# A change to a kernel

A Trainium2 kernel in raw Bass. Each change is traced through the code before it is run; then its result is given, and at the end why.

## The inputs

From the reference program:

~~~python
kernel_name = 'mk_early_fusion_embed_d1_tok_img768_r4_2b1ecd'
~~~

The reference program's inputs, by name, type and shape:

~~~text
x: float32 [64, 3, 224, 224]
x_txt: int32 [64, 32]
L0_tok_ln_gamma: float32 [3840]
L0_tok_ln_beta: float32 [3840]
L0_tok_W: float32 [3840, 192]
L0_tok_b: float32 [192]
L0_txt_tok_table: float32 [50257, 192]
L0_txt_pos_table: float32 [16, 192]
L0_txt_carry_W: float32 [192, 192]
L0_attn_Wqkv_w: float32 [576, 192]
L0_attn_Wqkv_b: float32 [576]
L0_attn_Wproj_w: float32 [192, 192]
L0_attn_Wproj_b: float32 [192]
L0_ffn_w1: float32 [768, 192]
L0_ffn_g1: float32 [192]
L0_ffn_w2: float32 [192, 768]
L0_ffn_g2: float32 [768]
~~~

## The kernel

This version passes the check below. Parts that the changes do not touch are left out, as marked.

~~~python
from contextlib import ExitStack
import concourse.bass as bass
from concourse import mybir
F32 = mybir.dt.float32
BF16 = mybir.dt.bfloat16
F16 = mybir.dt.float16
I32 = mybir.dt.int32
ALU = mybir.AluOpType
ACT = mybir.ActivationFunctionType
AX_X = mybir.AxisListType.X
IMAGES, CH, SIDE, PATCH = 64, 3, 224, 16
GRID = SIDE // PATCH
IMG_TOK, TXT_TOK, DIM = GRID * GRID, 32, 192
TOK = IMG_TOK + TXT_TOK
SHIFTS = 5
PATCH_DIM = PATCH * PATCH * SHIFTS * CH
HEADS, HD = 12, 16
HIDDEN = 4 * DIM
BASE = 16
ROWS_A = 8
TA = ROWS_A * GRID
TBI = IMG_TOK - TA
TB = TOK - TA
HALF = DIM // 2
GROUPS, PER = 3, 4
OFFS = PATCH // 2 + 1
LO, HI = CH * (PATCH + 2), 64 + CH * (PATCH + 2)
SK = TOK + TB
NCH = HIDDEN // 128
MAGIC16 = 1536.0
MAGIC32 = 12582912.0
NEG = -4.0e10
EPS_LN, EPS_RMS = 1e-5, 1e-6
READY1, READY2 = 40, 56
N_W = HIDDEN * DIM
MULT = 2 * OFFS
C_F32 = 128 + 128 + MULT + 128 + 1
PAIR = 2
STEPS = HEADS // PAIR
Q_SPAN = 32768.0
C_SEL = GROUPS * TB
C_MASK = C_SEL + TB
DENS = GROUPS * TOK
SPREAD = 18
def build(nc, x, x_txt, gamma, beta, tok_w, tok_b, table, pos, carry, qkv_w, qkv_b,
          proj_w, proj_b, w1, g1, w2, g2, cf, cb, out):
    ctx = ExitStack()
    with ctx:
        def sb(name, shape, dt=F32):
            return ctx.enter_context(nc.sbuf_tensor(name, shape, dt))
        def sem(name):
            return ctx.enter_context(nc.semaphore(name))
        h_all = sb("h_all", [128, 2 * IMAGES * DIM])
        xpix = [sb(f"xpix{i}", [128, GRID * SIDE]) for i in range(2)]
        side = [sb(f"side{i}", [128, IMG_TOK]) for i in range(2)]
        w_eff = sb("w_eff", [128, OFFS, DIM + 1])
        xsq = sb("xsq", [128, OFFS, IMG_TOK])
# ... lines 58 to 62 left out
        mult, mult_root = consts[:, 256:256 + OFFS], consts[:, 256 + OFFS:256 + MULT]
# ... lines 64 to 80 left out
        step1 = sb("step1", [128, IMAGES * 2])
        scale1 = sb("scale1", [128, IMAGES * 2])
        tok_t = sb("tok_t", [128, 2, DIM])
        xn = sb("xn", [128, 2, DIM])
        xnT = sb("xnT", [128, 2, TOK])
        wq_pad = sb("wq_pad", [128, 2, GROUPS, 128])
        bias_q = sb("bias_q", [128, DIM])
        fold = sb("fold", [128, PER * HD], F16)
        wp_pad = sb("wp_pad", [128, GROUPS, DIM])
        q_hi = [sb(f"q_hi{i}", [128, GROUPS, TOK], F16) for i in range(2)]
        q_lo = [sb(f"q_lo{i}", [128, GROUPS, TOK], F16) for i in range(2)]
        q_mix = [sb(f"q_mix{i}", [128, GROUPS, TOK], F16) for i in range(2)]
        vaug = sb("vaug", [128, 2, HEADS, 32])
# ... lines 94 to 96 left out
        rden = sb("rden", [128, GROUPS, TOK])
        aT = sb("aT", [128, GROUPS, TOK])
        den = sb("den", [PER * SPREAD, DENS // SPREAD])
        den_inv = sb("den_inv", [PER * SPREAD, DENS // SPREAD])
        den_rows = nc.dram_tensor("den_rows", (PER * SPREAD, DENS // SPREAD), F32, kind="Internal").ap()
# ... lines 102 to 112 left out
        def part(base, lo, n):
            return base[:, lo:lo + n]
        W_ALL = PATCH * DIM
# ... lines 116 to 120 left out
        w2n = part(h_all, 22656, 2 * HIDDEN)
        xsq_f = xsq[:, :, :].rearrange("p o t -> p (o t)")
        smallw = part(xsq_f, 0, 6 * DIM).rearrange("p (k d) -> p k d", d=DIM)
        carryT = part(xsq_f, 1152, 2 * DIM).rearrange("p (c k) -> p c k", c=2)
# ... lines 125 to 127 left out
        posn = part(o_f, 110, DIM)
        posT = part(o_f, 302, 4).rearrange("p (c k) -> p c k", c=2)
        posTr = part(o_f, 306, 256).rearrange("p (c k) -> p c k", c=2)
        rden_f = rden[:, :, :].rearrange("p g k -> p (g k)")
        rowb = part(rden_f, 0, 2 * DIM)
        posr = part(rden_f, 384, DIM)
        cb_f = part(xpix[1][:, :], 0, C_MASK)
        wq16_1 = part(xpix[1][:, :], 0, 576).bitcast(F16).rearrange("p (k d) -> p k d", d=DIM)
        wq16_2 = part(xpix[1][:, :], 576, 768).bitcast(F16).rearrange("p (k d) -> p k d", d=HIDDEN)
        wrnd = part(xpix[1][:, :], 1344, 1536)
        probs_f = probs[:, :, :, :].rearrange("p a b c -> p (a b c)")
        N_G = IMAGES * TXT_TOK // 128
        gath = part(probs_f, 0, N_G * DIM).rearrange("p (g d) -> p g d", d=DIM)
        wpn = part(probs_f, N_G * DIM, 2 * GROUPS * 128).rearrange("p (c g k) -> p c g k", c=2, g=GROUPS)
        gel = part(probs_f, 0, 4 * HIDDEN).rearrange("p (b t d) -> p b t d", b=2, t=2)
        q2 = part(probs_f, 4 * HIDDEN, HIDDEN).bitcast(F16).rearrange("p (t d) -> p t d", t=2)
        y = part(xpix[0][:, :], 0, 2 * DIM).rearrange("p (t d) -> p t d", t=2)
        v1 = sb("v1", [128, 2, DIM])
        q1 = part(xpix[0][:, :], 768, DIM).bitcast(F16).rearrange("p (t d) -> p t d", t=2)
        q1T = part(xpix[0][:, :], 960, 2 * TB).bitcast(F16).rearrange("p (t c k) -> p t c k", t=2, c=2)
        q2T = part(xpix[0][:, :], 1192, NCH * TB).bitcast(F16).rearrange("p (t c k) -> p t c k", t=2, c=NCH)
        v2 = part(xpix[1][:, :], 0, 4 * HIDDEN).rearrange("p (b t d) -> p b t d", b=2, t=2)
        gsq = xsq[:, :, :].rearrange("p o t -> p (o t)")[:, 0:2 * HIDDEN].rearrange("p (t d) -> p t d", t=2)
        ps = ctx.enter_context(nc.psum_tensor("ps", [128, 8, 512], F32))
        ps_tok = [ps[:, 0, 0:DIM + 1], ps[:, 0, 256:256 + DIM + 1]]
# ... lines 153 to 155 left out
        def bank16(b, n, dt):
            return ps[:, b, 0:n // 2].bitcast(dt)
# ... lines 158 to 171 left out
        s_zero = sem("buffers_filled")
        s_vset = sem("vector_setup_step")
        s_tset = sem("tensor_setup_step")
        s_pad = sem("pixels_cleared")
        s_x = [sem(f"pixels_loaded{i}") for i in range(2)]
        s_side = sem("side_pixels_ready")
        s_sq = sem("squares_ready")
        s_ssq = sem("squares_added")
        s_stat = sem("patch_stats_ready")
        s_statrd = sem("patch_stats_read")
        s_front = sem("patch_products_ready")
        s_tokrd = sem("patch_products_read")
        s_fvar = sem("patch_variance_ready")
        s_frstd = sem("patch_rstd_ready")
        s_vc = sem("vector_chain")
        s_lvar = sem("ln1_variance_ready")
        s_lrstd = sem("ln1_rstd_ready")
# ... lines 189 to 238 left out
        PAIRS = IMAGES // 2
        XDMA = 10
        MXR = 3
        OCS = 2
        V_FRONT = 5
        COLSUM = 11
        V_SETUP, T_SETUP = 73, 9
        W_LOADS = [3, 3, 3, 6, 6]
        S1_ROUNDS = [(0, 0, 3), (1, 0, 2), (1, 2, 3)]
        def after(eng, s, value):
            if not (isinstance(value, int) and value <= 0):
                eng.wait_ge(s, value)
        def apart(eng):
            eng.sem_inc(s_apart[eng], 1)
        def hcols(n, tile):
            return bass.ds(n * (2 * DIM) + tile * DIM, DIM)
        @block.sync
        def _(sp):
# ... lines 257 to 264 left out
            def rows_of(s, c):
                if s < 3:
                    return [(0, PATCH, PATCH * c)]
                if s == 3:
                    return [(1, PATCH, PATCH * c), (0, 1, 48 + c)]
                return [(0, PATCH - 1, PATCH * c + 1), (PATCH - 1, PATCH, 51 + c)]
            def load_shift(s):
                for c in range(CH):
                    for a, b, p in rows_of(s, c):
                        sp.dma_start(wraw[s][p:p + b - a, :, :], w5[a:b, :, s, c, :]).then_inc(s_wsrc[s], 16)
# ... lines 275 to 303 left out
            sp.wait_ge(s_zero, 5)
            sp.dma_start(bias_q[HALF:HALF + 1, :], qkv_b[0:DIM].rearrange("(a d) -> a d", a=1)).then_inc(s_setw, 16)
            for g in range(GROUPS):
                lo = PER * HD * g
# ... lines 308 to 313 left out
            def load_pixels(n, par):
                buf = xpix[par][:, :].rearrange("p (h w) -> p h w", h=GRID)
                rows = x[bass.ds(n, 1)].rearrange("a c (h i) w -> (a c) i h w", i=PATCH)
                for first, col in ((0, 0), (64, 1)):
                    for c in range(CH):
                        sp.dma_start(buf[first + PATCH * c:first + PATCH * (c + 1), :, 0:SIDE - col],
                                     rows[c][:, :, col:]).then_inc(s_x[par], 16)
                    sp.dma_start(buf[first + 48:first + 51, 1:GRID, 0:SIDE - col],
                                 rows[:, PATCH - 1, 0:GRID - 1, col:]).then_inc(s_x[par], 16)
                    sp.dma_start(buf[first + 51:first + 54, 0:GRID - 1, 0:SIDE - col],
                                 rows[:, 0, 1:GRID, col:]).then_inc(s_x[par], 16)
            sp.wait_ge(s_pad, 3)
            load_pixels(0, 0)
            sp.wait_ge(s_vset, V_SETUP)
            for k in range(4):
                dst = h_all[TBI:TB, :].rearrange("p (g k t d) -> p g k t d", k=4, t=2, d=DIM)[:, :, k, 1, :]
                sp.dma_start(dst, gath[32 * k:32 * k + 32, :, :]).then_inc(s_text, 16)
            sp.wait_ge(s_pad, 4)
            load_pixels(1, 1)
            def next_pixels(m, par):
                sp.wait_ge(s_front, m + 1)
                sp.wait_ge(s_sq, m + 1)
                load_pixels(m + 2, par)
            def turn_denominators(n):
                sp.wait_ge(s_oc, OCS * (n + 1))
                for j in range(PER):
                    row = 32 * j + HD
                    sp.dma_start(den[SPREAD * j:SPREAD * (j + 1), :],
                                 o_sb[row:row + 1, :, :].rearrange("p g k -> p (g k)")
                                 .rearrange("p (s k) -> p s k", s=SPREAD)).then_inc(s_den, 16)
                sp.wait_ge(s_rc, n + 1)
                sp.dma_start(den_rows, den_inv[:, :]).then_inc(s_row, 16)
                sp.wait_ge(s_row, 16 * (n + 1))
                after(sp, s_at, n)
                for j in range(PER):
                    src = den_rows[SPREAD * j:SPREAD * (j + 1), :].rearrange("s k -> (s k)")
                    sp.dma_start(rden[32 * j:32 * j + 32, :, :].rearrange("p g k -> p (g k)"),
                                 src.partition_broadcast(32)).then_inc(s_sh, 16)
            next_pixels(0, 0)
            next_pixels(1, 1)
            next_pixels(2, 0)
            def step_images(n, par, old=True, load=True):
                if old:
                    turn_denominators(n)
                if load:
                    next_pixels(n + 3, par)
# ... lines 360 to 373 left out
        N_SETW = 2 + 6 + 1 + 1 + 2 + 1 + 3 + 2
        N_GAM = sum(W_LOADS)
        @block.gpsimd
        def _(pool):
# ... lines 378 to 382 left out
            for g in range(N_G):
                nc.gpsimd.indirect_dma_start(out=gath[:, g, :], out_offset=None, in_=table,
                                             in_offset=bass.IndirectOffsetOnAxis(ap=idx[:, g:g + 1], axis=0)
                                             ).then_inc(s_gath, 16)
            def sides(m, par, count):
                pool.wait_ge(s_x[par], 16 * XDMA * count)
                edge = [t.rearrange("p (h w) -> p h w", h=GRID) for t in (side[par][:, :], xpix[par][:, :])]
                src = edge[1][:, :, PATCH - 1:SIDE - 1:PATCH]
                after(pool, s_lrstd, m - 1)
                apart(pool)
                nc.gpsimd.tensor_copy(edge[0][0:LO, :, 1:GRID], src[0:LO]).then_inc(s_side, 1)
                pool.wait_ge(s_side, 2 * m + 1)
                apart(pool)
                nc.gpsimd.tensor_copy(edge[0][64:HI, :, 0:GRID - 1], src[64:HI]).then_inc(s_side, 1)
                pool.wait_ge(s_side, 2 * m + 2)
            def add_squares(m):
                pool.wait_ge(s_sq, m + 1)
                after(pool, s_stat, m)
                for k, (out_, a, b) in enumerate(((xsq[0:HI, 0:4, :], xsq[0:HI, 0:4, :], xsq[0:HI, 4:8, :]),
                                                  (xsq[0:HI, 0:2, :], xsq[0:HI, 0:2, :], xsq[0:HI, 2:4, :]),
                                                  (xsq[0:HI, 0, :], xsq[0:HI, 0, :], xsq[0:HI, 1, :]),
                                                  (ssq_sb[0:HI, :], xsq[0:HI, 0, :], xsq[0:HI, 8, :]))):
                    nc.gpsimd.tensor_tensor(out_, a, b, ALU.add).then_inc(s_ssq, 1)
                    pool.wait_ge(s_ssq, 4 * m + k + 1)
            def patch_roots(m):
                pool.wait_ge(s_fvar, m + 1)
                nc.gpsimd.tensor_tensor(front_st[:, 8:10], front_st[:, 6:8], expo[:, 0:2],
                                        ALU.pow).then_inc(s_frstd, 1)
            def norm_roots(m):
                pool.wait_ge(s_lvar, m + 1)
                nc.gpsimd.tensor_tensor(ln_st[:, 18:20], ln_st[:, 16:18], expo[:, 0:2],
                                        ALU.pow).then_inc(s_lrstd, 1)
            def row_roots(m):
                pool.wait_ge(s_var2, m + 1)
                nc.gpsimd.tensor_tensor(rms[:, bass.ds(m * 2, 2)], ln_st[:, 32:34], expo[:, 0:2],
                                        ALU.pow).then_inc(s_rms, 1)
            zero = pool.to_reg(0.0)
            def clear_later(n, g):
                for e in range(2):
                    pool.wait_ge(s_p, STEPS * n + 2 * g + e + 1)
                    apart(pool)
                    both = probs[0:TB, g, 2 * e:2 * e + 2, 0:2 * TB].rearrange("p j (a k) -> p j a k", a=2)
                    nc.gpsimd.affine_select(both, both, [[0, 2], [0, 2], [1, TB]], ALU.is_ge, zero, base=0,
                                            channel_multiplier=-1).then_inc(s_causal, 1)
# ... lines 427 to 429 left out
            pool.wait_ge(s_tset, T_SETUP)
            nc.gpsimd.memset(xpix[1][:, :], 0.0).then_inc(s_pad, 1)
            pool.wait_ge(s_pad, 4)
            add_squares(0)
            def step_images(n, par, count, prev=True, old=True, newer=True, newest=True):
                if newer:
                    patch_roots(n + 2)
                if old:
                    clear_later(n, 0)
                if newest:
                    sides(n + 3, par, count)
                if old:
                    clear_later(n, 1)
                if newer:
                    norm_roots(n + 2)
                if old:
                    clear_later(n, 2)
                if prev:
                    row_roots(n - 2)
                if newest:
                    add_squares(n + 3)
# ... lines 451 to 463 left out
            def weight(n, b):
                after(pool, f_q2[0], n - 1)
                after(pool, f_q2[1], n - 1)
                for tile, P in enumerate((TA, TB)):
                    pool.wait_ge(f_g, 2 * n + tile + 1)
                    for lo in range(0, HIDDEN, HIDDEN // 4):
                        cols = slice(lo, lo + HIDDEN // 4)
                        last = nc.gpsimd.tensor_tensor(v2[0:P, b, tile, cols], gel[0:P, b, tile, cols],
                                                       g2_b[0:P, cols], ALU.mult)
                    last.then_inc(f_v2, 1)
            def gelu_roots(n, b):
                pool.wait_ge(f_ssq, 2 * n + 2)
                apart(pool)
                nc.gpsimd.tensor_scalar(ff_st[:, b, 18:20], gel_sum[:, b, :], EPS_RMS, None,
                                        ALU.add).then_inc(f_var, 1)
                pool.wait_ge(f_var, n + 1)
                nc.gpsimd.tensor_tensor(ff_st[:, b, 20:22], ff_st[:, b, 18:20], expo[:, 0:2],
                                        ALU.pow).then_inc(f_r1, 1)
# ... lines 482 to 490 left out
        def _(dve):
            V = nc.vector
            steps = [0]
            def step(ins):
                steps[0] += 1
                ins.then_inc(s_vset, 1)
                dve.wait_ge(s_vset, steps[0])
# ... lines 498 to 518 left out
            IN = CH * PATCH
# ... lines 520 to 607 left out
            def link(ins):
                links[0] += 1
                ins.then_inc(s_vc, 1)
                dve.wait_ge(s_vc, links[1] + links[0])
            def front(m, sums_read, rows_done, before_norm):
                dve.wait_ge(s_front, m + 1)
                dve.wait_ge(s_stat, m + 1)
                for tile, P in enumerate((TA, TBI)):
# ... lines 616 to 622 left out
                link(V.tensor_tensor(front_st[:, 4:6], front_st[:, 2:4], front_st[:, 4:6], ALU.subtract))
                V.tensor_scalar(front_st[:, 6:8], front_st[:, 4:6], EPS_LN, None, ALU.max).then_inc(s_fvar, 1)
                for tile, P in enumerate((TA, TBI)):
                    last = V.scalar_tensor_tensor(tok_t[0:P, tile, :], cs[0:P, :], front_st[0:P, tile:tile + 1],
# ... lines 627 to 643 left out
                link(last)
                V.tensor_scalar(ln_st[:, 16:18], ln_st[:, 13:16:2], EPS_LN, None, ALU.add).then_inc(s_lvar, 1)
                before_norm()
                dve.wait_ge(s_lrstd, m + 1)
# ... lines 648 to 654 left out
            def split_queries(m, b):
                dve.wait_ge(s_q, m + 1)
                V.scalar_tensor_tensor(q_mix[b][:, :, :], q_hi[b][:, :, :], low_rows, ps_q, ALU.mult,
                                       ALU.add).then_inc(s_mix, 1)
                V.tensor_tensor(q_lo[b][:, :, :], ps_q, q_hi[b][:, :, :], ALU.subtract).then_inc(s_lo, 1)
            def maxima(n, r):
                t, g0, g1 = S1_ROUNDS[r]
                k = (TA, TOK)[t]
                if r == 0:
                    after(dve, s_mt, n)
                dve.wait_ge(s_s1, MXR * n + r + 1)
                dst = nmax[0:TB, t, :].rearrange("p (j s) -> p j s", j=PER)[:, :, g0:g1]
                src = ps[0:TB, 4:4 + PER, 0:(g1 - g0) * k].rearrange("p b (g k) -> p b g k", k=k)
                V.tensor_reduce(dst, src, AX_X, ALU.max, negate=True).then_inc(s_mx, 1)
            def invert(n):
                dve.wait_ge(s_den, 16 * PER * (n + 1))
                V.reciprocal(den_inv[:, :], den[:, :]).then_inc(s_rc, 1)
            def normalise(n):
                dve.wait_ge(s_sh, 16 * PER * (n + 1))
                after(dve, s_z, n)
                V.tensor_tensor(aT[:, :, :], o_sb[:, :, :], rden[:, :, :], ALU.mult).then_inc(s_at, 1)
            def add_attention(n):
                dve.wait_ge(s_z, n + 1)
                for tile, P in enumerate((TA, TB)):
                    rows = h_all[0:P, hcols(n, tile)]
                    last = V.tensor_tensor(rows, ps[0:P, 1, tile * 256:tile * 256 + DIM], rows, ALU.add)
                last.then_inc(s_h2, 1)
            def measure(n):
                def chain(ins, k):
                    ins.then_inc(s_mean2, 1)
                    dve.wait_ge(s_mean2, n * 3 + k)
# ... lines 686 to 706 left out
                last.then_inc(s_peak, 1)
            def step_images(n, b, prev=True, old=True, new=True, newer=True):
                def weigh():
                    if prev:
                        normalise(n - 1)
                def split():
                    if new:
                        split_queries(n + 1, b)
                def add():
                    if prev:
                        add_attention(n - 1)
                if newer:
                    links[:] = [0, (n + 2) * V_FRONT]
                    front(n + 2, weigh, split, add)
                else:
                    weigh()
                    split()
                    add()
                if new:
                    maxima(n + 1, 0)
                    maxima(n + 1, 1)
                if old:
                    invert(n)
                if new:
                    maxima(n + 1, 2)
                if prev:
                    measure(n - 1)
# ... lines 734 to 755 left out
            F_LINKS = 4
            flinks = [0, None]
            def flink(ins):
                flinks[0] += 1
                ins.then_inc(f_vc, 1)
                dve.wait_ge(f_vc, flinks[1] + flinks[0])
            def centre(n):
                after(dve, f_q1, n)
                for tile, P in enumerate((TA, TB)):
                    ins = V.scalar_tensor_tensor(v1[0:P, tile, :], h_all[0:P, hcols(n, tile)],
                                                 mean2[0:P, bass.ds(n * 2 + tile, 1)], g1_b[0:P, :],
                                                 ALU.subtract, ALU.mult)
                ins.then_inc(f_v1, 1)
            def quantise_first(n):
                dve.wait_ge(f_v1, n + 1)
                after(dve, f_t1, n)
                for tile, P in enumerate((TA, TB)):
                    ins = V.scalar_tensor_tensor(q1[0:P, tile, :], v1[0:P, tile, :],
                                                 scale1[0:P, bass.ds(n * 2 + tile, 1)],
                                                 magic[0:P, :].to_broadcast([P, DIM]), ALU.mult, ALU.add)
                ins.then_inc(f_q1, 1)
            def final(n, b):
                dve.wait_ge(f_m2, n + 1)
                after(dve, f_out, 32 * n)
                for tile, P in enumerate((TA, TB)):
                    end = V.scalar_tensor_tensor(y[0:P, tile, :], ps[0:P, 1, tile * 256:tile * 256 + DIM],
                                                 ff_st[0:P, b, 42 + tile:43 + tile], h_all[0:P, hcols(n, tile)],
                                                 ALU.mult, ALU.add)
                end.then_inc(f_y, 1)
            def peaks(n, b):
                dve.wait_ge(f_v2, 2 * n + 2)
                for tile, P in enumerate((TA, TB)):
                    ins = V.tensor_reduce(ff_st[0:P, b, 26 + tile:27 + tile], v2[0:P, b, tile, :], AX_X, ALU.max,
                                          apply_absolute_value=True)
                flinks[:] = [0, n * F_LINKS]
                flink(ins)
            def second_scales(n, b):
                st = ff_st[:, b, :]
                after(dve, f_q2[0], n - 1)
                dve.wait_ge(f_r1, n + 1)
                flink(V.scalar_tensor_tensor(st[:, 28:30], st[:, 20:22], 1.0, st[:, 26:28], ALU.mult, ALU.mult))
                flink(V.scalar_tensor_tensor(st[:, 28:30], st[:, 28:30], 1e-5, unit, ALU.max, ALU.mult))
                flink(V.reciprocal(st[:, 32:34], st[:, 28:30]))
                assert flinks[0] == F_LINKS
                V.scalar_tensor_tensor(st[:, 42:44], st[:, 28:30], isw[:, 5:6], unit, ALU.mult, ALU.mult)
                V.scalar_tensor_tensor(st[:, 38:40], st[:, 32:34], 127.0, st[:, 20:22],
                                       ALU.mult, ALU.mult).then_inc(f_sc, 1)
            def quantise_second(n, b):
                dve.wait_ge(f_sc, n + 1)
                after(dve, f_t2, n)
                V.scalar_tensor_tensor(q2[0:TB, 1, :], v2[0:TB, b, 1, :], ff_st[0:TB, b, 39:40],
                                       magic[0:TB, :].to_broadcast([TB, HIDDEN]), ALU.mult,
                                       ALU.add).then_inc(f_q2[1], 1)
            def ffn_step(i, b, new=True, mid=True, last_=True):
                if new:
                    centre(i + 1)
                if last_:
                    final(i - 3, 1 - b)
                if mid:
                    peaks(i - 1, 1 - b)
                if new:
                    quantise_first(i + 1)
                if mid:
                    second_scales(i - 1, 1 - b)
                    quantise_second(i - 1, 1 - b)
# ... lines 821 to 825 left out
            ffn_step(3, 1)
            with dve.Fori(2, PAIRS - 1) as t:
                for b in range(2):
                    ffn_step(2 * t + b, b)
            ffn_step(IMAGES - 2, 0)
            ffn_step(IMAGES - 1, 1, new=False)
            ffn_step(IMAGES, 0, new=False)
            ffn_step(IMAGES + 1, 1, new=False, mid=False)
            ffn_step(IMAGES + 2, 0, new=False, mid=False)
        @block.scalar
        def _(act):
            A = nc.scalar.activation
            def edge_squares(m, par, count):
                act.wait_ge(s_x[par], 16 * XDMA * count)
                after(act, s_ssq, 4 * m)
                act.wait_ge(s_side, 2 * (m + 1))
                pixels = xpix[par][0:HI, :].rearrange("p (t m e) -> p e m t", m=8, e=2)[:, 0]
                for o in (0, 7):
                    A(xsq[0:HI, o, :], pixels[:, o, :], ACT.Square, scale=mult_root[0:HI, o:o + 1])
                A(xsq[0:HI, 8, :], side[par][0:HI, :], ACT.Square, scale=mult_root[0:HI, 8:9])
            def inner_squares(m, par):
                pixels = xpix[par][0:HI, :].rearrange("p (t m e) -> p e m t", m=8, e=2)[:, 0]
                A(xsq[0:HI, 1:7, :], pixels[:, 1:7, :], ACT.Square, scale=mult_root[0:HI, 1:2]).then_inc(s_sq, 1)
            def exps(n, g):
                act.wait_ge(s_s2, GROUPS * n + g + 1)
                after(act, s_o, GROUPS * n)
                for e in range(2):
                    A(probs[0:TB, g, 2 * e:2 * e + 2, :], ps[0:TB, 4 + 2 * e:6 + 2 * e, 0:SK], ACT.Exp,
                      scale=isw[0:TB, 7:8]).then_inc(s_p, 1)
            def copy_turned(m):
                act.wait_ge(s_xt, m + 1)
                after(act, s_qp, m)
                A(xnT[0:HALF, :, :], ps[0:HALF, 1, 0:2 * TOK].rearrange("p (c k) -> p c k", c=2),
                  ACT.Copy).then_inc(s_xts, 1)
            def copy_attended(n, lo, hi):
                act.wait_ge(s_o, GROUPS * n + hi)
                after(act, s_at, n)
                A(o_sb[:, lo:hi, :], ps_o[:, lo:hi, :], ACT.Copy).then_inc(s_oc, 1)
            def high_queries(m, b):
                act.wait_ge(s_qp, m + 1)
                A(q_hi[b][:, :, :], ps_q, ACT.Copy).then_inc(s_q, 1)
            def copy_values(m):
                act.wait_ge(s_vp, m + 1)
                after(act, s_o, GROUPS * m)
                A(vaug[0:TB, :, :, 0:HD],
                  ps[0:TB, 1, :].rearrange("p (t d) -> p t d", t=2)[:, :, 0:DIM]
                  .rearrange("p t (h d) -> p t h d", d=HD), ACT.Copy, scale=isw[0:TB, 8:9]).then_inc(s_v, 1)
            def copy_maxima(m):
                act.wait_ge(s_mt, m + 1)
                after(act, s_s2, GROUPS * m)
                A(aux[:, :], bank16(1, SK, BF16), ACT.Copy).then_inc(s_aux, 1)
            def step_images(n, b, par, count, old=True, new=True, newer=True, newest=True):
                if old:
                    exps(n, 0)
                if new:
                    high_queries(n + 1, b)
                if old:
                    exps(n, 1)
                    exps(n, 2)
                if old:
                    copy_attended(n, 0, 2)
                if newest:
                    edge_squares(n + 3, par, count)
                if old:
                    copy_attended(n, 2, 3)
                if newer:
                    copy_turned(n + 2)
                if newest:
                    inner_squares(n + 3, par)
                if new:
                    copy_values(n + 1)
                    copy_maxima(n + 1)
            act.wait_ge(s_gam, 16 * N_GAM)
            for s in (1, 2):
                act.wait_ge(s_wsrc[s], 16 * W_LOADS[s])
                for j in range(PATCH):
                    last = A(wraw[s][0:CH * PATCH, j, :], wraw[s][0:CH * PATCH, j, :], ACT.Copy,
                             scale=gam_s[0:CH * PATCH, s, j:j + 1])
                last.then_inc(s_wact, 1)
            act.wait_ge(s_ffw, 48)
            act.wait_ge(s_vset, COLSUM)
            spare = ps[:, 1:4, :].rearrange("p b k -> p (b k)")
            A(spare[:, 0:NCH * DIM], w1n, ACT.Abs, accum_out=colsum[:, 0:1]).then_inc(s_abs, 1)
            act.wait_ge(s_abs, 1)
            A(spare[0:HALF, 0:2 * HIDDEN], w2n[0:HALF], ACT.Abs, accum_out=colsum[0:HALF, 1:2]).then_inc(s_abs, 1)
            act.wait_ge(s_vset, V_SETUP)
            edge_squares(0, 0, 1)
            inner_squares(0, 0)
            step_images(-2, 1, 1, 1, old=False, new=False)
            step_images(-1, 0, 0, 2, old=False)
            step_images(0, 1, 1, 2)
            step_images(1, 0, 0, 3)
            with act.Fori(1, PAIRS - 2) as t:
                for par in range(2):
                    step_images(2 * t + par, 1 - par, 1 - par, t + 2 + par)
            step_images(IMAGES - 4, 1, 1, PAIRS)
            step_images(IMAGES - 3, 0, 0, None, newest=False)
            step_images(IMAGES - 2, 1, 1, None, newer=False, newest=False)
            step_images(IMAGES - 1, 0, 0, None, new=False, newer=False, newest=False)
            def quantise(n, b):
                act.wait_ge(f_sc, n + 1)
                after(act, f_t2, n)
                A(q2[0:TA, 0, :], v2[0:TA, b, 0, :], ACT.Copy, bias=MAGIC16,
                  scale=ff_st[0:TA, b, 38:39]).then_inc(f_q2[0], 1)
            def ffn_step(i, b, new=True, mid=True):
                m, j = i + 1, i - 1
                if new:
                    act.wait_ge(f_t1, m + 1)
                    after(act, f_m1, 2 * m)
                    for tile, P in enumerate((TA, TB)):
                        src = bank16(0, 4 * TB, F16).rearrange("p (t c k) -> p t c k", t=2, c=2)
                        ins = A(q1T[0:HALF, tile, :, 0:P], src[0:HALF, tile, :, 0:P], ACT.Copy, bias=-MAGIC16)
                    ins.then_inc(f_t1s, 1)
                if mid:
                    quantise(j, 1 - b)
                if new:
                    after(act, f_v2, 2 * m - 2)
                    for tile, P in enumerate((TA, TB)):
                        act.wait_ge(f_m1, 2 * m + tile + 1)
                        A(gel[0:P, 1 - b, tile, :].rearrange("p (c d) -> p c d", c=2),
                          ps[0:P, 2 + 2 * tile:4 + 2 * tile, 0:HIDDEN // 2], ACT.Gelu,
                          scale=step1[0:P, bass.ds(m * 2 + tile, 1)]).then_inc(f_g, 1)
                if mid:
                    act.wait_ge(f_t2, j + 1)
# ... lines 950 to 954 left out
                if new:
                    after(act, f_r1, m - 1)
                    for tile, P in enumerate((TA, TB)):
                        act.wait_ge(f_g, 2 * m + tile + 1)
                        A(gsq[0:P, tile, :], gel[0:P, 1 - b, tile, :], ACT.Square, scale=HIDDEN ** -0.5,
                          accum_out=gel_sum[0:P, 1 - b, tile:tile + 1]).then_inc(f_ssq, 1)
            act.wait_ge(f_sc1, 1)
# ... lines 962 to 966 left out
            ffn_step(3, 1)
            with act.Fori(2, PAIRS - 1) as t:
                for b in range(2):
                    ffn_step(2 * t + b, b)
            ffn_step(IMAGES - 2, 0)
            ffn_step(IMAGES - 1, 1, new=False)
            ffn_step(IMAGES, 0, new=False)
        @block.tensor
        def _(pe):
            MM, TR = nc.tensor.matmul, nc.tensor.transpose
            def patches(m, par, count, first, end):
                if first == 0:
                    pe.wait_ge(s_x[par], 16 * XDMA * count)
                    pe.wait_ge(s_side, 2 * (m + 1))
                    after(pe, s_tokrd, m)
                for i in range(first, end):
                    tile, o = i // OFFS, i % OFFS
                    lo, P = ((0, TA), (TA, TBI))[tile]
                    if o < 8:
                        src = xpix[par][0:HI, :].rearrange("p (t k) -> p t k", k=PATCH)[:, lo:lo + P, 2 * o]
                    else:
                        src = side[par][0:HI, lo:lo + P]
                    last = MM(ps_tok[tile][0:P, :], src, w_eff[0:HI, o, :], start=(o == 0), stop=(o == OFFS - 1))
                if end == 2 * OFFS:
                    last.then_inc(s_front, 1)
            pe.wait_ge(s_bw, 32)
            for k in range(30):
                last = MM(ps[0:1, 5, 256:256 + DIM], beta_n[:, k:k + 1], wnat[:, k, :], start=(k == 0), stop=(k == 29))
            last.then_inc(s_beta, 1)
            pe.wait_ge(s_abs, 2)
            pe.wait_ge(s_vset, READY1)
            MM(ps[:, 7, 0:3], ones[:, :], colsum[:, :], start=True, stop=True).then_inc(s_tset, 1)
            for k, bank in ((0, 2), (2, 3)):
                for c in range(2):
# ... lines 1001 to 1004 left out
            for g in range(GROUPS):
                for r in range(2):
                    lo = (g % 2) * DIM + r * HALF
                    last = TR(ps[:, 4 + g // 2, lo:lo + HALF], wpn[0:HALF, r, g, :], ident[0:HALF, 0:HALF])
            last.then_inc(s_tset, 1)
            pe.wait_ge(s_weff, 1)
            patches(0, 0, 1, 0, 2 * OFFS)
            pe.wait_ge(s_vset, READY2)
            for c in range(2):
                dst = bank16(6 + c, HIDDEN, F16)
                for k in range(NCH):
                    last = TR(dst[0:HALF, 128 * k:128 * k + 128], wq16_1[:, k, c * HALF:(c + 1) * HALF],
                              ident_h[:, :])
# ... lines 1018 to 1026 left out
            pe.wait_ge(s_vset, READY2 + 1)
            for m in range(OFFS):
                last = MM(ps[:, 2, 0:DIM], ones[0:HI, :], w_eff[0:HI, m, 0:DIM], start=(m == 0), stop=(m == OFFS - 1))
            last.then_inc(s_tset, 1)
            pe.wait_ge(s_vset, READY2 + 6)
            for c in range(2):
                MM(ps[:, 4, 0:DIM], posTr[0:HALF, c, :], carryT[0:HALF, c, :], start=(c == 0), stop=False)
            MM(ps[:, 4, 0:DIM], rev, posn[0:BASE, :], start=False, stop=True).then_inc(s_tset, 1)
            pe.wait_ge(s_vset, READY2 + 12)
            MM(ps[:, 5, 0:DIM], ones[0:1, :], rowb[0:1, 0:DIM], start=True, stop=True).then_inc(s_tset, 1)
            pe.wait_ge(s_vset, V_SETUP)
            def square_turn(m):
                pe.wait_ge(s_ssq, 4 * (m + 1))
                for tile, (lo, P) in enumerate(((0, TA), (TA, TBI))):
                    last = MM(ps_stat[0:P, tile:tile + 1], ssq_sb[0:HI, lo:lo + P], ones[0:HI, 0:1],
                              start=True, stop=True)
                last.then_inc(s_stat, 1)
            def turn(n):
                pe.wait_ge(s_xn, n + 1)
                after(pe, s_h2, n - 2)
                for c in range(2):
                    for tile, P in enumerate((TA, TB)):
                        lo = c * TOK + tile * TA
                        last = TR(ps[0:HALF, 1, lo:lo + P], xn[0:P, tile, c * HALF:(c + 1) * HALF], ident[0:P, 0:P])
                last.then_inc(s_xt, 1)
            def queries(n):
                pe.wait_ge(s_xts, n + 1)
                after(pe, s_oc, OCS * (n - 1))
                for g in range(GROUPS):
                    for c in range(2):
                        K = HALF + 1 - c
                        last = MM(ps_q[:, g, :], wq_pad[0:K, c, g, :],
                                  xnT[0:K, c, :], start=(c == 0), stop=(c == 1))
                last.then_inc(s_qp, 1)
            def token_values(n, b, newer):
                pe.wait_ge(s_mix, n + 1)
                if newer:
                    pe.wait_ge(s_xts, n + 2)
                else:
                    pe.wait_ge(s_h2, n - 1)
                for tile, lo in enumerate((0, TA)):
                    for g in range(GROUPS):
                        at = tile * 256 + g * PER * HD
                        last = MM(ps[0:TB, 1, at:at + PER * HD], q_mix[b][:, g, lo:lo + TB], fold[:, :],
                                  start=True, stop=True)
                last.then_inc(s_vp, 1)
# ... lines 1073 to 1091 left out
            def turn_maxima(n):
                pe.wait_ge(s_mx, MXR * (n + 1))
                pe.wait_ge(s_v, n + 1)
                dst = bank16(1, SK, BF16)
                for lo, P, t in ((0, TB, 1), (TB, TA, 0), (TOK, TB, 1)):
                    last = TR(dst[:, lo:lo + P], nmax[0:P, t, :], ident_b[0:P, 0:P])
                last.then_inc(s_mt, 1)
            def scores(n, b, g):
                if g == 0:
                    pe.wait_ge(s_aux, n + 1)
                    pe.wait_ge(s_lo, n + 1)
                else:
                    pe.wait_ge(s_p, STEPS * n + 2 * g)
                for j in range(PER):
                    rows = slice(32 * j, 32 * j + 32)
                    MM(ps[0:TB, 4 + j, 0:SK], sel[rows, g, :], aux[rows, :], start=True, stop=False,
                       skip_group_check=True)
                for lo, hi, at in ((0, TOK, TB), (TA, TOK, 0)):
                    for part_ in (q_hi[b], q_lo[b]):
                        for j in range(PER):
                            rows = slice(32 * j, 32 * j + 32)
                            last = MM(ps[0:TB, 4 + j, at:at + hi - lo], part_[rows, g, lo:lo + TB],
                                      q_mix[b][rows, g, lo:hi], start=False, stop=(part_ is q_lo[b] and lo > 0),
                                      skip_group_check=True)
                last.then_inc(s_s2, 1)
            def values(n, g, new):
                pe.wait_ge(s_causal, STEPS * n + 2 * g + 2)
                if g == 0 and new:
                    pe.wait_ge(s_lo, n + 2)
                for tile, (lo, K, at, end) in enumerate(((0, TA, TB, SK), (TA, TB, 0, TB))):
                    for j in range(PER):
                        last = MM(ps_o[32 * j:32 * j + 32, g, lo:TOK], vaug[0:K, tile, PER * g + j, :],
                                  probs[0:K, g, j, at:end], start=(tile == 0), stop=(tile == 1),
                                  skip_group_check=True)
                last.then_inc(s_o, 1)
            def project(n):
                pe.wait_ge(s_at, n + 1)
                for tile, (lo, P) in enumerate(((0, TA), (TA, TB))):
                    for g in range(GROUPS):
                        last = MM(ps[0:P, 1, tile * 256:tile * 256 + DIM], aT[:, g, lo:lo + P], wp_pad[:, g, :],
                                  start=(g == 0), stop=(g == GROUPS - 1))
                last.then_inc(s_z, 1)
            P1, P2, P3, P4 = 2, 4, 9, 14
            def step_images(n, b, par, count, prev=True, old=True, new=True, newer=True, newest=True):
                def part_of_patches(first, end):
                    if newest:
                        patches(n + 3, par, count, first, end)
                if old:
                    scores(n, 1 - b, 0)
                if newer:
                    square_turn(n + 2)
                if new:
                    queries(n + 1)
                if old:
                    scores(n, 1 - b, 1)
                if prev:
                    project(n - 1)
                if old:
                    scores(n, 1 - b, 2)
                    values(n, 0, new)
                    values(n, 1, new)
                part_of_patches(0, P1)
                if new:
                    score_round(n + 1, b, 0)
                if old:
                    values(n, 2, new)
                if newer:
                    turn(n + 2)
                part_of_patches(P1, P2)
                if new:
                    score_round(n + 1, b, 1)
                    token_values(n + 1, b, newer)
                part_of_patches(P2, P3)
                if new:
                    score_round(n + 1, b, 2)
                part_of_patches(P3, P4)
                if new:
                    turn_maxima(n + 1)
                part_of_patches(P4, 2 * OFFS)
# ... lines 1171 to 1182 left out
            def turn_first(n):
                pe.wait_ge(f_q1, n + 1)
                after(pe, f_t1s, n)
                dst = bank16(0, 4 * TB, F16).rearrange("p (t c k) -> p t c k", t=2, c=2)
                for tile, P in enumerate((TA, TB)):
                    for c in range(2):
                        last = TR(dst[0:HALF, tile, c, 0:P], q1[0:P, tile, c * HALF:(c + 1) * HALF],
                                  ident_h[0:P, 0:P])
                last.then_inc(f_t1, 1)
            def ffn_first(n):
                pe.wait_ge(f_t1s, n + 1)
                for tile, P in enumerate((TA, TB)):
                    if tile == 0:
                        after(pe, f_g, 2 * n)
                    for half in range(2):
                        for c in range(2):
                            last = MM(ps[0:P, 2 + 2 * tile + half, 0:HIDDEN // 2], q1T[0:HALF, tile, c, 0:P],
                                      w1t[0:HALF, c, half * (HIDDEN // 2):(half + 1) * (HIDDEN // 2)],
                                      start=(c == 0), stop=(c == 1))
                    last.then_inc(f_m1, 1)
            def turn_second(n):
                after(pe, f_t2s, n)
                for tile, P in enumerate((TA, TB)):
                    pe.wait_ge(f_q2[tile], n + 1)
                    dst = bank16(6 + tile, NCH * TB, F16).rearrange("p (c k) -> p c k", c=NCH)
                    for c in range(NCH):
                        last = TR(dst[:, c, 0:P], q2[0:P, tile, 128 * c:128 * c + 128], ident_h[0:P, 0:P])
                last.then_inc(f_t2, 1)
            def ffn_second(n):
                pe.wait_ge(f_t2s, n + 1)
                after(pe, f_y, n)
                for tile, P in enumerate((TA, TB)):
                    for c in range(NCH):
                        last = MM(ps[0:P, 1, tile * 256:tile * 256 + DIM], q2T[:, tile, c, 0:P], w2t[:, c, :],
                                  start=(c == 0), stop=(c == NCH - 1))
                last.then_inc(f_m2, 1)
            def ffn_step(i, new=True, mid=True, last_=True):
                if new:
                    turn_first(i + 1)
                if last_:
                    ffn_second(i - 2)
                if new:
                    ffn_first(i + 1)
                if mid:
                    turn_second(i - 1)
# ... lines 1228 to 1247 left out
    count = np.zeros((LO, 18), np.float32)
# ... lines 1249 to 1270 left out
_INS = ['x', 'x_txt', 'L0_tok_ln_gamma', 'L0_tok_ln_beta', 'L0_tok_W', 'L0_tok_b', 'L0_txt_tok_table',
        'L0_txt_pos_table', 'L0_txt_carry_W', 'L0_attn_Wqkv_w', 'L0_attn_Wqkv_b', 'L0_attn_Wproj_w',
        'L0_attn_Wproj_b', 'L0_ffn_w1', 'L0_ffn_g1', 'L0_ffn_w2', 'L0_ffn_g2']
def kernel(**inputs):
# ... lines 1275 to 1279 left out
    for name in _INS:
        a = np.ascontiguousarray(inputs[name])
        arrays["in_" + name] = a
        args.append(nc.dram_tensor("in_" + name, a.shape, mybir.dt.from_np(a.dtype), kind="ExternalInput").ap())
    for name, a in zip(("const_f", "const_b"), shape_constants()):
        arrays[name] = a
        args.append(nc.dram_tensor(name, a.shape, F32, kind="ExternalInput").ap())
    args.append(nc.dram_tensor("out_0", (IMAGES, TOK, DIM), F32, kind="ExternalOutput").ap())
# ... lines 1288 to 1291 left out
~~~

## The check

Each version is built for the chip and then run in the instruction-level simulator with its race detector on. The run must end, and the outputs must be finite and agree with the reference within bounds. A version can fail by a data race, a semaphore race, a deadlock, NaN or inf, wrong values, a read of memory that it has not written, or a refusal by the build. The simulator fills memory that was never written with NaN and refuses most reads of bytes that still belong to an earlier tile. The race detector takes semaphore waits and drains, with what follows from them, as order. Queue order serves between TensorE's matmuls and transposes, except in the row-tile case below; on another engine it does not order a compute instruction's write after an earlier compute instruction's read, whatever the distance. It also counts as data races, when nothing orders them, two engines on one PSUM bank and 32-partition quadrant, reads included; two matmuls from different row tiles of one tiling mode into one bank and quadrant; and two Pool instructions in which different Q7 cores both read or both write the same 16 partitions, the cores being counted from each operand's start partition. A wait on an engine's compute instruction covers its earlier compute instructions. Most reads of SBUF or PSUM bytes last written under another tensor's name are refused, padding included.

## Change 1, to the kernel above

~~~diff
--- before.py
+++ after.py
@@ -84,7 +84,7 @@
         xn = sb("xn", [128, 2, DIM])
         xnT = sb("xnT", [128, 2, TOK])
         wq_pad = sb("wq_pad", [128, 2, GROUPS, 128])
-        bias_q = sb("bias_q", [128, DIM])
+        pix = sb("pix", [128, 8, IMG_TOK])
         fold = sb("fold", [128, PER * HD], F16)
         wp_pad = sb("wp_pad", [128, GROUPS, DIM])
         q_hi = [sb(f"q_hi{i}", [128, GROUPS, TOK], F16) for i in range(2)]
@@ -131,6 +131,7 @@
         rden_f = rden[:, :, :].rearrange("p g k -> p (g k)")
         rowb = part(rden_f, 0, 2 * DIM)
         posr = part(rden_f, 384, DIM)
+        bias_q = aT[:, 0, 0:DIM]
         cb_f = part(xpix[1][:, :], 0, C_MASK)
         wq16_1 = part(xpix[1][:, :], 0, 576).bitcast(F16).rearrange("p (k d) -> p k d", d=DIM)
         wq16_2 = part(xpix[1][:, :], 576, 768).bitcast(F16).rearrange("p (k d) -> p k d", d=HIDDEN)
@@ -142,7 +143,7 @@
         gel = part(probs_f, 0, 4 * HIDDEN).rearrange("p (b t d) -> p b t d", b=2, t=2)
         q2 = part(probs_f, 4 * HIDDEN, HIDDEN).bitcast(F16).rearrange("p (t d) -> p t d", t=2)
         y = part(xpix[0][:, :], 0, 2 * DIM).rearrange("p (t d) -> p t d", t=2)
-        v1 = sb("v1", [128, 2, DIM])
+        v1 = tok_t
         q1 = part(xpix[0][:, :], 768, DIM).bitcast(F16).rearrange("p (t d) -> p t d", t=2)
         q1T = part(xpix[0][:, :], 960, 2 * TB).bitcast(F16).rearrange("p (t c k) -> p t c k", t=2, c=2)
         q2T = part(xpix[0][:, :], 1192, NCH * TB).bitcast(F16).rearrange("p (t c k) -> p t c k", t=2, c=NCH)
@@ -175,6 +176,7 @@
         s_pad = sem("pixels_cleared")
         s_x = [sem(f"pixels_loaded{i}") for i in range(2)]
         s_side = sem("side_pixels_ready")
+        s_pix = sem("pixels_regrouped")
         s_sq = sem("squares_ready")
         s_ssq = sem("squares_added")
         s_stat = sem("patch_stats_ready")
@@ -331,8 +333,8 @@
             sp.wait_ge(s_pad, 4)
             load_pixels(1, 1)
             def next_pixels(m, par):
-                sp.wait_ge(s_front, m + 1)
-                sp.wait_ge(s_sq, m + 1)
+                sp.wait_ge(s_pix, 2 * (m + 1))
+                sp.wait_ge(s_side, 2 * (m + 1))
                 load_pixels(m + 2, par)
             def turn_denominators(n):
                 sp.wait_ge(s_oc, OCS * (n + 1))
@@ -835,17 +837,20 @@
         @block.scalar
         def _(act):
             A = nc.scalar.activation
-            def edge_squares(m, par, count):
+            def regroup(m, par, count, tile):
+                lo, P = ((0, TA), (TA, TBI))[tile]
                 act.wait_ge(s_x[par], 16 * XDMA * count)
+                after(act, s_front, m)
+                pixels = xpix[par][0:HI, :].rearrange("p (t m e) -> p e m t", m=8, e=2)[:, 0]
+                A(pix[0:HI, :, lo:lo + P], pixels[:, :, lo:lo + P], ACT.Copy).then_inc(s_pix, 1)
+            def squares(m, par):
+                act.wait_ge(s_pix, 2 * (m + 1))
                 after(act, s_ssq, 4 * m)
                 act.wait_ge(s_side, 2 * (m + 1))
-                pixels = xpix[par][0:HI, :].rearrange("p (t m e) -> p e m t", m=8, e=2)[:, 0]
                 for o in (0, 7):
-                    A(xsq[0:HI, o, :], pixels[:, o, :], ACT.Square, scale=mult_root[0:HI, o:o + 1])
+                    A(xsq[0:HI, o, :], pix[0:HI, o, :], ACT.Square, scale=mult_root[0:HI, o:o + 1])
                 A(xsq[0:HI, 8, :], side[par][0:HI, :], ACT.Square, scale=mult_root[0:HI, 8:9])
-            def inner_squares(m, par):
-                pixels = xpix[par][0:HI, :].rearrange("p (t m e) -> p e m t", m=8, e=2)[:, 0]
-                A(xsq[0:HI, 1:7, :], pixels[:, 1:7, :], ACT.Square, scale=mult_root[0:HI, 1:2]).then_inc(s_sq, 1)
+                A(xsq[0:HI, 1:7, :], pix[0:HI, 1:7, :], ACT.Square, scale=mult_root[0:HI, 1:2]).then_inc(s_sq, 1)
             def exps(n, g):
                 act.wait_ge(s_s2, GROUPS * n + g + 1)
                 after(act, s_o, GROUPS * n)
@@ -877,21 +882,22 @@
             def step_images(n, b, par, count, old=True, new=True, newer=True, newest=True):
                 if old:
                     exps(n, 0)
+                if newest:
+                    regroup(n + 3, par, count, 0)
                 if new:
                     high_queries(n + 1, b)
                 if old:
                     exps(n, 1)
                     exps(n, 2)
+                if newest:
+                    regroup(n + 3, par, count, 1)
                 if old:
                     copy_attended(n, 0, 2)
-                if newest:
-                    edge_squares(n + 3, par, count)
-                if old:
                     copy_attended(n, 2, 3)
                 if newer:
                     copy_turned(n + 2)
                 if newest:
-                    inner_squares(n + 3, par)
+                    squares(n + 3, par)
                 if new:
                     copy_values(n + 1)
                     copy_maxima(n + 1)
@@ -909,8 +915,9 @@
             act.wait_ge(s_abs, 1)
             A(spare[0:HALF, 0:2 * HIDDEN], w2n[0:HALF], ACT.Abs, accum_out=colsum[0:HALF, 1:2]).then_inc(s_abs, 1)
             act.wait_ge(s_vset, V_SETUP)
-            edge_squares(0, 0, 1)
-            inner_squares(0, 0)
+            regroup(0, 0, 1, 0)
+            regroup(0, 0, 1, 1)
+            squares(0, 0)
             step_images(-2, 1, 1, 1, old=False, new=False)
             step_images(-1, 0, 0, 2, old=False)
             step_images(0, 1, 1, 2)
@@ -976,14 +983,16 @@
             MM, TR = nc.tensor.matmul, nc.tensor.transpose
             def patches(m, par, count, first, end):
                 if first == 0:
-                    pe.wait_ge(s_x[par], 16 * XDMA * count)
+                    pe.wait_ge(s_pix, 2 * m + 1)
                     pe.wait_ge(s_side, 2 * (m + 1))
                     after(pe, s_tokrd, m)
                 for i in range(first, end):
                     tile, o = i // OFFS, i % OFFS
+                    if i == OFFS:
+                        pe.wait_ge(s_pix, 2 * (m + 1))
                     lo, P = ((0, TA), (TA, TBI))[tile]
                     if o < 8:
-                        src = xpix[par][0:HI, :].rearrange("p (t k) -> p t k", k=PATCH)[:, lo:lo + P, 2 * o]
+                        src = pix[0:HI, o, lo:lo + P]
                     else:
                         src = side[par][0:HI, lo:lo + P]
                     last = MM(ps_tok[tile][0:P, :], src, w_eff[0:HI, o, :], start=(o == 0), stop=(o == OFFS - 1))
~~~

### Trace

1. Hunks in order.
 - `bias_q` tensor removed; `pix` [128, 8, 196] F32 added (6272 B per partition).
 - `bias_q = aT[:, 0, 0:DIM]`, a view of 192 of aT's 228 columns.
 - `v1 = tok_t`, same shape [128, 2, 192], saving 1536 B; `bias_q` saves 768 B.
 - New semaphore `s_pix`.
 - `next_pixels` waits on `s_pix` 2(m+1) and `s_side` 2(m+1) instead of `s_front` and `s_sq`.
 - ACT: `edge_squares`/`inner_squares` become `regroup` (two halves, xpix to pix) and `squares` (pix to xsq).
 - ACT `step_images` reordered: regroup 0 after `exps(n, 0)`, regroup 1 after `exps(n, 2)`, squares after `copy_turned`.
 - ACT prologue: regroup(0) twice, then squares(0), after `act.wait_ge(s_vset, V_SETUP)`.
 - PE `patches`: `s_x` wait replaced by `s_pix` 2m+1, a second wait 2m+2 at i = 9; moving xpix slices replaced by `pix[0:HI, o, lo:lo + P]`.

2. Space. Net growth is 6272 - 768 - 1536 = 3968 B per partition. Several `sb` lines are left out, so no total can be formed; the sum is skipped.

3. `bias_q` in aT. The SP DMA writes `bias_q[HALF:HALF + 1, :]`, partition 96, during setup. The view bears aT's own name. The first printed steady write of aT is `normalise(0)`, which follows `s_sh` 64, many semaphores after setup. The setup reader lies in left-out lines. Nothing printed overlaps it.

4. `v1 = tok_t`. `centre` writes v1 in the second phase. The last use under the name `tok_t` is in `front(63)` on DVE (partly left out), before `s_xn` for image 63. PE `turn(63)` waits on `s_xn`; its results lead through `s_xts`, `s_qp`, `s_s1` to DVE's wait in `maxima(63, 0)`, which covers the earlier DVE reads. The write comes after that.

5. Legality. `regroup` reads SBUF, writes SBUF on ACT, partitions 0 to 117, three dims; `pixels` takes even columns, m = 8 per token, so pix[o, t] is xpix[16t + 2o], the same element as the former slice `2 * o`. The halves are 112 and 84 tokens, 196 in all. Values agree, and every pix element is written before use once the waits hold. `HI` rows between `LO` and 64 come from the cleared xpix, guarded by `s_pad` before the loads.

6. `next_pixels(m)`. xpix of image m is read by ACT regroup (two increments, `s_pix` 2(m+1)) and by Pool `sides` (`s_side` 2(m+1)). PE and squares no longer read xpix. Side pixels are rewritten by `sides(m+2)` under `s_lrstd` m+1, as before; that follows `s_front` m+1, and `s_stat` m+1 through the squares. Both are required by `front`. So reload is covered.

7. The prologue's first trip on PE. The order on PE is: transposes of wpn, `pe.wait_ge(s_weff, 1)`, `patches(0, 0, 1, 0, 2 * OFFS)`, then `pe.wait_ge(s_vset, READY2)` and the rest of setup. With m = 0 the new first wait is `s_pix >= 1`. Formerly it was `s_x[0] >= 160`, met by DMAs that SP starts after `s_pad` 3. Question: who raises `s_pix` to 1, and when?

8. Only ACT's `regroup` increments `s_pix`. Its first call is `regroup(0, 0, 1, 0)`, directly after `act.wait_ge(s_vset, V_SETUP)` with V_SETUP = 73. So PE stays in front of `patches(0)` until DVE has made 73 setup steps. Each step is `ins.then_inc(s_vset, 1)` by DVE's own `step`.

9. Question: can DVE reach 73 while PE is held before `patches(0)`? Printed setup work still ahead on PE:
 - at `s_vset` READY2 = 56, the `wq16_1` transposes into banks 6 and 7;
 - at 57, the `w_eff` column sums into bank 2, with an `s_tset` increment;
 - at 62, the `posTr`/`carryT` products into bank 4, with an increment;
 - at 68, `rowb` spread into bank 5, with an increment.
 After these comes `pe.wait_ge(s_vset, V_SETUP)`. Their results lie in PSUM. The Trainium skill's PSUM page allows only VectorE and ScalarE to read it; GpSimd and DMA cannot. ACT's printed prologue between `s_gam` and `V_SETUP` reads none of these banks, so DVE must be the consumer. The DVE setup lines 520 to 607 are left out, yet PE's waits at 57, 62, 68 and 73, interleaved with `s_tset` increments, have the shape of an exchange in which DVE's later steps wait on PE.

10. Is there another way for the results to be consumed after step 73? Banks 4 and 5 are overwritten by score work and bank 2 by `ps_q`/attention work once PE passes `V_SETUP`; that wait must therefore mean that DVE has read them. So some steps up to 73 need PE's increments that come after `patches(0)`. The circle is: PE waits on `s_pix` 1, ACT waits on `s_vset` 73, DVE waits on `s_tset` from PE. Pool does not break it either: it stands at `pool.wait_ge(s_tset, T_SETUP)` with T_SETUP = 9, before clearing xpix[1].

11. Remaining places, the order of pix writes against ACT's own reads. `squares(0)` reads pix, then `regroup(1, ..., 0)` in step -2 writes it, after waits `s_x[1]` 160 and `s_front` 1. `s_front` 1 follows PE's `patches(0)`, which needs `s_pix` 2 and `s_side` 2 only; neither covers `squares(0)`. By the check's rule, ACT queue order does not order that write after the read. The same holds for `squares(1)` and `regroup(2, ..., 0)` in step -1. From step 0 on, `exps(n, 0)` waits on `s_s2`, whose scores wait on `s_aux` from `copy_maxima`, issued after the previous squares; that closes the middle and last trips (regroup(63) in step 60).

12. Steady deadlock check. In step n ACT waits on `s_front` n+3, from `patches(n+2)` completed in PE step n-1; PE's `patches(n+3)` second half needs regroup 1, which follows `exps(n, 2)`, whose scores PE issues earlier. No circle there.

13. Weighing. The prologue circle stands on every schedule and is met at image 0. The unordered pix rewrite in steps -2 and -1 is a genuine second fault, but ACT never reaches it if it is stuck at `V_SETUP`. The forecast is a hang in setup, with a data race as the alternative should the unseen DVE steps not need PE.

Verdict before the run: it deadlocks (chance of passing: 3 in 100).

### Result

The version deadlocked.

~~~text
DeadlockException: Deadlock detected!
simulate(): machine quiescent with 10 timeline(s) still parked — deadlock:
  Core 0: DVE waits for PE, PE waits for ACT, ACT waits for DVE.
  The program has branches, so an instruction said to be still to come may never run.
  Core 0: DVE is stuck at I-1245 (TensorCopy, kernel.py:590): tensor_setup_step (Sem120) is 4 and must be >= 5. PE I-3044 (Matmult, kernel.py:1025) would add 1, but comes 30 instructions after I-3012, where PE is stuck; 4 more instructions would add to it.
  Core 0: PE is stuck at I-3012 (EventSemaphore, just before kernel.py:998): pixels_regrouped (Sem125) is 0 and must be >= 1. ACT I-2371 (Activation, kernel.py:845) would add 1, but comes 1 instruction after I-2370, where ACT is stuck; 15 more instructions would add to it.
  Core 0: ACT is stuck at I-2370 (EventSemaphore, just before kernel.py:845): vector_setup_step (Sem119) is 62 and must be >= 73. DVE I-1245 (TensorCopy, kernel.py:590) would add 1, but DVE is stuck at it; 10 more instructions would add to it.
  Core 0: SP is stuck at I-139 (DMACopy, kernel.py:332): vector_setup_step (Sem119) is 62 and must be >= 73. DVE I-1245 (TensorCopy, kernel.py:590) would add 1, but DVE is stuck at it; 10 more instructions would add to it.
  Core 0: PL is stuck at I-580 (Memset, kernel.py:433): tensor_
~~~

## Trying a fix

Steps 7 to 10 found this circle; the message confirms DVE at `tensor_setup_step` 4 of 5, PE at `pixels_regrouped` 0 of 1, ACT at `vector_setup_step` 62 of 73. Image 0's regroups must precede that ACT wait; step 11's hidden rewrite race needs an `s_sq` wait.

~~~diff
--- before.py
+++ after.py
@@ -842,4 +842,5 @@
                 act.wait_ge(s_x[par], 16 * XDMA * count)
                 after(act, s_front, m)
+                after(act, s_sq, m)
                 pixels = xpix[par][0:HI, :].rearrange("p (t m e) -> p e m t", m=8, e=2)[:, 0]
                 A(pix[0:HI, :, lo:lo + P], pixels[:, :, lo:lo + P], ACT.Copy).then_inc(s_pix, 1)
@@ -915,7 +916,7 @@
             act.wait_ge(s_abs, 1)
             A(spare[0:HALF, 0:2 * HIDDEN], w2n[0:HALF], ACT.Abs, accum_out=colsum[0:HALF, 1:2]).then_inc(s_abs, 1)
-            act.wait_ge(s_vset, V_SETUP)
             regroup(0, 0, 1, 0)
             regroup(0, 0, 1, 1)
+            act.wait_ge(s_vset, V_SETUP)
             squares(0, 0)
             step_images(-2, 1, 1, 1, old=False, new=False)
~~~

The first regroups need only image 0's DMAs, which SP issues before its own `V_SETUP` wait, and they write `pix`, which no setup buffer shares. `squares(0)` stays behind the wait, since `xsq` holds setup data. `s_sq` reaching m comes from `squares(m - 1)`, issued earlier on ACT, so it adds no circle and orders the rewrite. No space is added. The remaining risk is a left-out line that uses `bias_q`, `tok_t` or `aT`. Chance of passing: 85 in 100.

The patched version passed the check.

The run confirms that the deadlock is gone and that the whole program passes; it was not run on a chip. The patch cures the circle. "must precede" is too strong: the printed lines also leave room to move PE's `patches(0, 0, 1, 0, 2 * OFFS)` behind its own V_SETUP wait, untried. A wait that covers the earlier squares, or an explicit drain on ACT after them, is needed for images 1 and 2 before tile 0, and `s_sq` gives such a wait; another semaphore raised after those squares, such as `s_ssq`, could give it too, so "needs an `s_sq` wait" is also too strong. Elsewhere the `s_sq` wait repeats existing order. It was not tested alone. No part of the change is given up.

## Why change 1 failed

Waits whose only increments lie behind one another never end. The rule is in the code. Before the change PE waited there on `s_x[par]`, raised by DMAs that SP issues ahead of V_SETUP, so that wait was outside the circle. A chip would hang likewise, since the engines run their own streams and synchronise through semaphores. For the second fault the check's rule decides: ACT's queue does not order a write after an earlier read.

The trace in hindsight. The forecast was right. Steps 7 to 10 decided it.

Step 1 is false in "moving xpix slices": `src` is the second argument of `MM`, the stationary operand; `w_eff` is the moving one. Its "aT's 228 columns" are those of one group only: `aT` has `GROUPS` = 3 groups of 228, and the view lies in group 0.

Steps 9 and 10 inferred DVE's dependence from left-out lines; the message settles it. Steps 3 and 4 also rested on left-out lines.

Step 11's second fault recounts correctly from the code, but the failing version never reached it. The patched version does not have it: `after(act, s_sq, m)` orders each rewrite of `pix` after the earlier squares. No run showed that race by itself.

To carry over. When a wait is moved to a semaphore that another engine raises, check what that engine waits on before the increment that is needed, and whether that depends, directly or through other engines, on work queued behind the moved wait.
